# A change to a kernel

A Trainium2 kernel in Tile. Each change is traced through the code before it is run; then its result is given, and at the end why.

## The inputs

The reference program's inputs, by name, type and shape:

~~~text
x: float32 [4, 128, 96, 96]
L0_conv_in_proj_w: float32 [512, 32]
L0_conv_in_proj_b: float32 [512]
L0_conv_dw_w: float32 [256, 1, 5]
L0_conv_ssm_in_w: float32 [32, 256]
L0_conv_ssm_delta_w: float32 [32, 256]
L0_conv_ssm_delta_b: float32 [32]
L0_conv_ssm_b_w: float32 [32, 256]
L0_conv_ssm_b_b: float32 [32]
L0_conv_ssm_c_w: float32 [32, 256]
L0_conv_ssm_c_b: float32 [32]
L0_conv_ssm_d: float32 [32]
L0_conv_ssm_out_w: float32 [256, 32]
L0_conv_mix_w: float32 [256, 64]
L0_conv_mix_b: float32 [256]
L0_conv_out_proj_w: float32 [128, 256]
L0_conv_out_proj_b: float32 [128]
L0_conv_fuse_w: float32 [128, 512]
L0_conv_fuse_b: float32 [128]
~~~

## The kernel

This version passes the check below. Parts that the changes do not touch are left out, as marked.

~~~python
from contextlib import ExitStack
import concourse.bass as bass
import concourse.tile as tile
from concourse import mybir
from concourse._compat import with_exitstack
from concourse.masks import make_identity
F32 = mybir.dt.float32
I32 = mybir.dt.int32
AF = mybir.ActivationFunctionType
ALU = mybir.AluOpType
P = 128
B, DIM, HH, WW = 4, 128, 96, 96
L = HH * WW
HID, MH, K = 256, 32, 5
GN_GROUPS, GN_EPS = 32, 1e-5
DMIN, DMAX = 0.999, 0.9999
MID, HALF = 0.99945, 0.00044998
PAD = K // 2
R = 4
LN = 16
NS = HH // LN
N = LN * WW // R
M = WW // R
LAG = 6
UB = 8
NP = NS * R
# ... lines 27 to 36 left out
):
    nc = tc.nc
    wp = ctx.enter_context(tc.tile_pool(name="weights", bufs=1))
    big = ctx.enter_context(tc.tile_pool(name="big", bufs=1))
    sp = ctx.enter_context(tc.tile_pool(name="stats", bufs=2))
    ps = ctx.enter_context(tc.tile_pool(name="psum", bufs=1, space=bass.MemoryType.PSUM))
    dp = ctx.enter_context(tc.tile_pool(name="kept", bufs=1, space=bass.MemoryType.DRAM))
    acc = big.tile([P, HH, R, M], F32, name="acc")
    accf = acc.rearrange("p h r m -> p (h r m)")
    x_in = [big.tile([P, R, N + 1], F32, name=f"x_in{s}") for s in range(2)]
# ... lines 47 to 49 left out
        for order, dirs in (("V", ((0, 2), (1, 3))), ("H", ((2, 0), (3, 1))))
    ]
    units = []
    for ph, (b, order, dirs) in enumerate(phases):
        for st in range(NS):
# ... lines 55 to 70 left out
    NU = len(units)
    psum = ps.tile([P, 8, 512], F32, name="psum")
    SSM, TAPS, PROJ = 0, 0, (4, 5)
    FRONT = (7, 6, 2, 3)
    GATE = {True: (6, 4, 5, 7), False: (4, 7, 6, 5)}
    def plan(with_front):
        return (PROJ, FRONT[:2]) if with_front else (FRONT[:2], PROJ)
    def bank(i):
        return psum[:, i, :]
    def mm(o, col, lhsT, rhs, start, stop):
        r = slice(32 * col, 32 * col + 32)
        nc.tensor.matmul(o[r, : rhs.shape[-1]], lhsT, rhs, start=start, stop=stop,
                         skip_group_check=True)
    gmeans = wp.tile([P, 2, P], F32, name="gmean")
# ... lines 85 to 87 left out
    for base, step, mult in ((0, -per, 1), (per - 1, per, -1)):
# ... lines 89 to 97 left out
    for e in range(2):
        nc.gpsimd.tensor_copy(gmeans[:, 1, bass.ts(e, 64)], gmeans[:, 0, bass.ts(1 - e, 64)])
    gmask = wp.tile([P, 4], F32, name="gmask")
    nc.gpsimd.memset(gmask, 1.0)
    for base, step, mult in ((0, -MH, 1), (MH - 1, MH, -1)):
        nc.gpsimd.affine_select(
            out=gmask,
            in_=gmask,
# ... lines 106 to 111 left out
    SC = 384
    NSC = L // SC
    stats, free = {}, [FRONT[1]]
    def stats_of(b):
        if b not in stats:
            stats[b] = sp.tile([P, NSC, 6], F32, tag="bn", name=f"bn_{b}")
        return stats[b]
    def product(o, lhsT, rhs):
        for c in range(4):
            mm(o, c, lhsT[:, 32 * c : 32 * c + 32], rhs, True, True)
    def stats_finish(b):
        mv = sp.tile([P, 2], F32, tag="mv", name=f"mv_{b}")
        nc.vector.bn_aggr(mv, stats[b].rearrange("p c s -> p (c s)"))
        yield
        pm = bank(free[0])
        product(pm[:, 0:1], gmean, mv[:, 0:1])
        mean = sp.tile([P, 1], F32, tag="mean", name=f"mean_{b}")
        nc.vector.tensor_copy(mean, pm[:, 0:1])
        dev = sp.tile([P, 1], F32, tag="dev", name=f"dev_{b}")
        nc.vector.tensor_sub(dev, mv[:, 0:1], mean)
        ex = sp.tile([P, 1], F32, tag="ex", name=f"ex_{b}")
        nc.vector.scalar_tensor_tensor(ex, dev, dev, mv[:, 1:2], ALU.mult, ALU.add)
        gm4 = sp.tile([P, 4], F32, tag="gm4", name=f"gm4_{b}")
        nc.vector.tensor_scalar_mul(gm4, gmask, mean)
        yield
        pv = bank(free[0])
        for e in range(2):
            product(pv[:, e : e + 1], gmeans[:, e, :], ex)
        var = sp.tile([P, 2], F32, tag="var", name=f"var_{b}")
        nc.vector.tensor_scalar_add(var, pv[:, 0:2], GN_EPS)
        inv = sp.tile([P, 2], F32, tag="inv", name=f"inv_{b}")
        if b == b0:
            std = sp.tile([P, 2], F32, tag="err", name="std")
            nc.scalar.activation(std, var, AF.Sqrt)
            nc.scalar.activation(first_table, std[:, 0:1], AF.Silu)
            nc.vector.reciprocal(inv, std)
        else:
            bits = inv.bitcast(I32)
            nc.vector.tensor_single_scalar(bits, var.bitcast(I32), 1, ALU.logical_shift_right)
            nc.vector.tensor_scalar(bits, bits, -1.0, float(0x5F3759DF), ALU.mult, ALU.add)
            err = sp.tile([P, 2], F32, tag="err", name=f"err_{b}")
            for turn in range(3):
                if turn:
                    yield
                nc.gpsimd.tensor_mul(err, inv, inv)
                nc.gpsimd.tensor_mul(err, err, var)
                nc.gpsimd.tensor_scalar(err, err, -0.5, 1.5, ALU.mult, ALU.add)
                nc.gpsimd.tensor_mul(inv, inv, err)
        yield
        wns = sp.tile([P, 2, P], F32, tag="wn", name=f"wn_{b}")
        for e in range(2):
            nc.vector.tensor_scalar_mul(wns[:, e, :], w_in[:, e, :], inv[:, e : e + 1])
        wn = wns[:, 0, :]
        bn = sp.tile([P, 8], F32, tag="bnorm", name=f"bnorm_{b}")
        stats[b] = (wns, bn)
        yield
        pb = bank(free[0])
        product(pb[:, 0:4], wn, gm4)
        if b == b0:
            for g in range(4):
                for q in range(R):
                    mm(pb[:, 4 + g : 5 + g], q, wn[0:32, 32 * g : 32 * g + 32], mean[0:32, :], True, True)
            nc.vector.tensor_sub(bn, b_in, pb[:, 0:8])
        else:
            nc.vector.tensor_sub(bn[:, 0:4], b_in[:, 0:4], pb[:, 0:4])
            spread = sp.tile([P, 4], F32, tag="spread", name=f"spread_{b}")
            shift = sp.tile([P, 1], F32, tag="shift", name=f"shift_{b}")
            nc.vector.tensor_copy(shift, pb[:, 0:1])
            nc.vector.tensor_scalar_mul(spread, gmask, shift)
            yield
            pq = bank(free[0])
            for q in range(R):
                mm(pq[:, 0:4], q, id32, spread, True, True)
            nc.vector.tensor_sub(bn[:, 4:8], b_in[:, 4:8], pq[:, 0:4])
        nc.vector.tensor_scalar_mul(bn[:, 2:4], bn[:, 2:4], 0.5)
    def half(s):
        return slice(64 * s, 64 * s + 64)
    def fresh(step):
        return step * UB < NU and step % NS < NS // 2
    def load_front(step, s, r, q):
        if fresh(step):
            un = units[step * UB + s]
            nc.sync.dma_start(
                x_in[s][r, q, :], xs[un["b"], un["lay"], r, q, bass.ds(un["st"] * N, N + 1)]
            )
    def gate_at(un):
        return (un["p"] + PAD) % R, (un["p"] + PAD) // R
    def mirror(n):
        return None if n % NP < NP // 2 else NP - 1 - n % NP
    def load_gate(i):
        if i < NU and mirror(i // 2) is None:
            un = units[i]
            q, _ = gate_at(un)
            nc.sync.dma_start(
                x_in[un["s"]][half(1 - un["s"]), q, :],
                xs[un["b"], un["lay"], half(1 - un["s"]), q, bass.ds(un["st"] * N, N + 1)],
            )
    def load(src, name, queue=nc.sync):
        t = wp.tile(list(src.shape), F32, tag=name, name=name)
        queue.dma_start(t, src)
        return t
    def load_x(chunks):
        for c, n in chunks:
            nc.sync.dma_start(accf[:, bass.ds(c * SC, n * SC)], xr[b0, :, bass.ds(c * SC, n * SC)])
            for e in range(c, c + n):
                nc.vector.bn_stats(stats_of(b0)[:, e, :], accf[:, bass.ts(e, SC)])
    b0 = phases[0][0]
    mid = wp.tile([P, 1], F32, name="mid")
    nc.gpsimd.memset(mid, MID)
    first_table = wp.tile([P, 1], F32, name="first_table")
    nc.gpsimd.memset(first_table, 1.0)
    nc.scalar.activation(first_table, first_table, AF.Sqrt)
    w_small = load(small, "small", nc.scalar)
    load_x([(0, 1), (1, 1), (2, 1), (3, 2), (5, 2), (7, 3), (10, 4), (14, 4), (18, 4), (22, 2)])
    w_out_fuse = load(fuse, "fuse")
    w_main = load(main, "main")
    for s in range(2):
        load_front(0, s, half(s), slice(0, R))
    for i in range(UB):
        load_gate(i)
    w_dw = w_small[:, 0:64].rearrange("p (s g m) -> p s g m", s=2, g=4)
    b_in, w_tap, b_proj = w_small[:, 64:72], w_small[:, 72:77], w_small[:, 77:79]
    d_sb, b_mix, b_out, b_fuse = (w_small[:, a:b] for a, b in ((79, 80), (80, 82), (82, 83), (83, 84)))
    w_out = w_out_fuse[:, 0:HID]
    w_fuse = w_out_fuse[:, HID : HID + 4 * P].rearrange("p (d c) -> p d c", d=4)
    w_mix = w_out_fuse[:, HID + 4 * P :].rearrange("p (j c) -> p j c", j=2)
    w_in, w_proj = (
        w_main[:, bass.ts(e, HID)].rearrange("p (j c) -> p j c", j=2) for e in range(2)
    )
    w_so = w_main[:, bass.ts(2, HID)]
    def less_of(p):
        return 1 if p < 2 else 0
    def less_rows(s, p):
        low = 64 * ((less_of(p) + s + 1) % 2)
        return slice(low, low + 64)
    band = wp.tile([P, 2, R, 4, 32], F32, name="band")
    less = wp.tile([P, R, 4, 32], F32, name="less")
    w_fin = wp.tile([P, 4, 2, P], F32, name="w_fin")
    b_fin = wp.tile([P, 1], F32, name="b_fin")
    id32 = wp.tile([P, 32], F32, name="id32")
    ident = wp.tile([P, P], F32, name="ident")
    make_identity(nc, ident)
    for q in range(R):
        r = slice(32 * q, 32 * q + 32)
        nc.gpsimd.tensor_copy(id32[r, :], ident[r, r])
    for s in range(2):
        for p in range(R):
            for k in range(2):
                r, to = slice(0, P), band[:, s, p]
                if k == less_of(p):
                    r, to = less_rows(s, p), less[:, p]
                m = R * k - p + R - 1
                shape = [r.stop - r.start, 4, 32]
                nc.gpsimd.tensor_mul(
                    to[r],
                    id32[r].unsqueeze(1).broadcast_to(shape),
# ... lines 268 to 273 left out
    wk = ctx.enter_context(tc.tile_pool(name="work", bufs=2))
    gates = [wk.tile([P, 2, 2, N], F32, tag=f"gate{e}", bufs=1, name=f"gate{e}") for e in range(2)]
    kept = [
        [dp.tile([P, 2, 2, N], F32, tag=f"kept{e}_{m}", name=f"kept{e}_{m}") for m in range(NP // 2 - 2)]
# ... lines 278 to 280 left out
    def chunks_of(t):
        un = units[2 * t]
        b, k = un["b"] + 1, t % R
        if un["order"] == "V" and b < B and k > 1:
            return [(b, un["st"] * R + 2 * (k - 2) + e) for e in range(2)]
        return []
    def load_chunks(t):
        for b, c in chunks_of(t):
            chunks[b, c] = wk.tile([P, SC], F32, tag="xs", bufs=4, name=f"xs_{b}_{c}")
            nc.sync.dma_start(chunks[b, c], xr[b, :, bass.ts(c, SC)])
    def stats_chunks(t):
        for b, c in chunks_of(t):
            nc.vector.bn_stats(stats_of(b)[:, c, :], chunks.pop((b, c)))
    sils = {}
    kept_sil = [
        [
            [
                dp.tile([P, 2, 2, N + 1], F32, tag=f"sil{e}_{st}_{g}", name=f"sil{e}_{st}_{g}")
# ... lines 299 to 303 left out
    ]
    def front(i, banks):
        for _ in front_parts(i, banks):
            pass
    def front_parts(i, banks, half=False):
        step, g = divmod(i, R)
        if step * UB >= NU:
            return
        st = step % NS
# ... lines 313 to 317 left out
        elif g == 0 and fresh(step):
            sils[step] = wk.tile([P, 2, 2, 4, N + 1], F32, tag="sil", name=f"sil_{step}")
# ... lines 320 to 324 left out
        after_front(step, g)
    def edges(step, g, j, engine):
        sil = sils[step]
        if j == 0:
            for s in range(2):
                engine.memset(sil[64 * s : 64 * s + 64, s, 0, g, 0:1], 0.0)
        elif g < 2:
            engine.memset(sil[:, :, 1, g, 0:1], 0.0)
    def after_front(step, g):
        for s in range(2):
            load_front(step + 1, s, slice(64 * s + 32, 64 * s + 64), slice(g, g + 1))
        if g == R - 1:
            for s in range(2):
                load_front(step + 1, s, slice(64 * s, 64 * s + 32), slice(0, R))
        if step % NS < NS // 2 - 1:
            to_keep.append((step, g))
        if step > 1:
            keep_silu(1)
    to_keep = []
    def keep_silu(n):
        for step, g in to_keep[:n]:
            nc.sync.dma_start(kept_sil[step // NS % 2][step % NS][g], sils[step][:, :, :, g, :])
        del to_keep[:n]
    def load_silu(step, gs):
        if 0 in gs:
            sils[step] = wk.tile([P, 2, 2, 4, N + 1], F32, tag="sil", name=f"sil_{step}")
        for g in gs:
            nc.sync.dma_start(
                sils[step][:, :, :, g, :], kept_sil[step // NS % 2][NS - 1 - step % NS][g]
            )
    def in_proj(step, g, s, j, bk):
        wn = stats[units[step * UB]["b"]][0]
        r = slice(64 * s + 32 * j, 64 * s + 32 * j + 32)
        for c in range(4):
            m, q = (c, g) if j else (g, R - 1 - c if s else c)
            mm(bank(bk), c, wn[r, s, 32 * m : 32 * m + 32], x_in[s][r, q, :], True, True)
    def silu(step, g, s, j, bk):
        bn = stats[units[step * UB]["b"]][1]
        nc.scalar.activation(
            sils[step][:, s, j, g, :],
            bank(bk)[:, : N + 1],
            AF.Silu,
            bias=bn[:, 1:2] if j else bn[:, 4 + g : 5 + g],
        )
    def compute_front(step, g, banks, half=False):
        parts = [(s, j) for s in range(2) for j in range(2)]
        for s, j in parts:
            in_proj(step, g, s, j, banks[2 * s + j])
        yield
        for s, j in parts:
            silu(step, g, s, j, banks[2 * s + j])
            if half and (s, j) == (0, 1):
                yield
    def gate(bi, s, j, to):
        un = units[bi]
        q, off = gate_at(un)
        r = slice(64 * (1 - s) + 32 * j, 64 * (1 - s) + 32 * j + 32)
        nc.tensor.matmul(bank(to)[:, :N], stats[un["b"]][0][r, s, :], x_in[s][r, q, off : off + N],
                         start=True, stop=True)
    turning = (6, 0, 2)
    def ssm(bi, s):
        k = bi - NU + 8 + s
        return turning[k % 3] if bi >= NU - 8 else SSM + 2 * s
    def out_of(bi, s, j):
        z = tbs[bi]
        r = slice(64 * j + 32 * s, 64 * j + 32 * s + 32)
        nc.tensor.matmul(bank(ssm(bi, s) + j)[:, :N], w_so[r, bass.ts(j, P)], z[r, :],
                         start=bi not in seeded, stop=True, skip_group_check=True)
    seeded = set()
    def under(bi, s):
        seeded.add(bi)
        nc.scalar.copy(psum[:, ssm(bi, s) : ssm(bi, s) + 2, :N], us[bi][:, s])
    def sigmoids(bi, to):
        bn = stats[units[bi]["b"]][1]
        n = bi // 2
        gv = gates[n % 2]
        for s in range(2):
            for j in (1, 0) if s and to == GATE[False] else (0, 1):
                nc.scalar.activation(
                    gv[:, s, j, :],
                    bank(to[2 * s + j])[:, :N],
                    AF.Tanh,
                    bias=bn[:, 2 + j : 3 + j],
                    scale=0.5,
                )
            load_gate(bi + s + UB)
        if n % NP < NP // 2 - 2:
            nc.sync.dma_start(kept[n // NP % 2][n % NP], gv)
    old_gates = {}
    def load_kept(n):
        m = mirror(n)
        if n < NU // 2 - R and m is not None and m < NP // 2 - 2:
            old_gates[n] = gates[m % 2]
            nc.sync.dma_start(old_gates[n], kept[n // NP % 2][m])
    def load_last(t):
        n = NU // 2 - R
        if t == n:
            lasts.append(wk.tile([P, 2, 2, 4, N + 1], F32, tag="sil", name="last_gates"))
        for e in ((0, 1), (), (2,), (3,))[t - n]:
            old_gates[n + e] = lasts[0][:, :, :, e, :N]
            nc.sync.dma_start(old_gates[n + e], kept[n // NP % 2][mirror(n + e)])
    lasts = []
    def gates_and_out(bi, with_front):
        to = GATE[with_front] if bi else (4, 5, 7, 6)
        if bi == 0:
            for s in range(2):
                for j in range(2):
                    out_of(bi, s, j)
            for s in range(2):
                for j in range(2):
                    gate(bi, s, j, to[2 * s + j])
            sigmoids(bi, to)
            return
        gate(bi, 0, 0, to[0])
        gate(bi, 0, 1, to[1])
        if with_front:
            gate(bi, 1, 0, to[2])
            out_of(bi, 1, 0)
            out_of(bi, 0, 0)
            out_of(bi, 0, 1)
            out_of(bi, 1, 1)
            gate(bi, 1, 1, to[3])
        else:
            out_of(bi, 1, 0)
            gate(bi, 1, 0, to[2])
            out_of(bi, 1, 1)
            out_of(bi, 0, 1)
            out_of(bi, 0, 0)
            gate(bi, 1, 1, to[3])
        sigmoids(bi, to)
    def gating(bi, s):
        v = units[bi + s]["v"] = us[bi][:, s]
        m = mirror(bi // 2)
        if m is None:
            g = gates[bi // 2 % 2][:, s]
        else:
            g = old_gates.get(bi // 2, gates[m % 2])[:, 1 - s, :, ::-1]
        pz = psum[:, ssm(bi, s) : ssm(bi, s) + 2, :N]
        if bi == 0 and s == 0:
            for e in range(2):
                pe = psum[:, SSM + 2 * e : SSM + 2 * e + 2, :N]
                nc.vector.tensor_add(pe, pe, us[bi][:, e])
        elif bi and bi not in seeded:
            nc.vector.tensor_add(pz, pz, v)
        nc.vector.scalar_tensor_tensor(v, g, 1.0, pz, ALU.add, ALU.mult)
    us = {}
    def columns(step, sil, k):
        if fresh(step):
            return sil[..., k : k + N]
        return sil[..., 1 - k : 1 - k + N][..., ::-1]
    def blocks(step):
        return [sils[step][:, s if fresh(step) else 1 - s, 0] for s in range(2)]
    def conv(i, banks):
        step, p = units[i]["step"], units[i]["p"]
        sil, k, b0 = blocks(step), less_of(p), min(banks)
        for s in range(2):
            for g in range(4):
                mm(bank(b0 + s), g, band[:, s, p, g, :], columns(step, sil[s][:, g, :], 1 - k),
                   True, False)
    def conv_less(i, banks):
        step, p = units[i]["step"], units[i]["p"]
        sil, k, b0 = blocks(step), less_of(p), min(banks)
        for g in range(4):
            for s in range(2):
                r = less_rows(s, p)
                mm(bank(b0 + s), g, less[r, p, g, :], columns(step, sil[s][r, g, :], k),
                   False, True)
        if banks == PROJ:
            for s in range(2):
                nc.scalar.copy(us[i][:, s, 0, :], bank(b0 + s)[:, :N])
        else:
            nc.scalar.copy(us[i][:, :, 0, :], psum[:, b0 : b0 + 2, :N])
    def new_u(i):
        us[i] = wk.tile([P, 2, 2, N], F32, tag="u", bufs=LAG + 2, name=f"u_{units[i]['id']}")
    def taps(i, ks, first=None):
        un = units[i]
        step = un["step"]
        sil = sils[step][:, :, 1] if fresh(step) else sils[step][:, ::-1, 1, ::-1]
        part = psum[:, TAPS : TAPS + 2, :N]
        for k in ks:
            off, q = divmod(un["p"] + k, R)
            src = columns(step, sil[:, :, q, :], off)
            if k == 0 and first:
                first.tensor_scalar_mul(part, src, w_tap[:, 0:1])
            elif k == 0:
                nc.scalar.activation(part, src, AF.Copy, scale=w_tap[:, 0:1])
            else:
                nc.vector.scalar_tensor_tensor(
                    us[i][:, :, 1, :] if k == K - 1 else part,
                    src,
                    w_tap[:, k : k + 1],
                    part,
                    ALU.mult,
                    ALU.add,
                )
    scans, tbs, tms = {}, {}, {}
    qb, qc, qa, qs = (slice(MH * i, MH * (i + 1)) for i in range(4))
    def proj(i, banks, apart=False):
        step, p = units[i]["step"], units[i]["p"]
        if step not in scans:
            t0 = wk.tile([P, N, R], F32, tag="t0", name=f"t0_{step}")
            scans[step] = t0.rearrange("p n r -> p r n")
        ta = scans[step]
        tb = tbs[i] = wk.tile([P, N], F32, tag="t1", bufs=LAG + 1, name=f"t1_{units[i]['id']}")
        turns = [(e, j) for j in ((1, 0) if i else (0, 1)) for e in range(2)]
        apart = apart or not i
        for e, j in sorted(turns) if apart and i else turns:
            if i == 0 and (e, j) == (0, 0):
                first = front_parts(R, (5, 4, 2, 3), half=True)
                next(first)
                next(first)
                first_tap(2)
                for _ in first:
                    pass
            for c, cols in enumerate(((qb, qb, qa, qa), (qs, qs, qc, qc))[e]):
                first, end = (j == 0, j == 1) if apart else (j == 1, j == 0)
                mm(bank(banks[e]), c, w_proj[:, j, cols], us[i][:, c % 2, j, :], first, end)
        pa, pb = (bank(bk)[:, :N] for bk in banks)
        tm = tms[i] = wk.tile([P, N], F32, tag="tm", name=f"tm_{units[i]['id']}")
        nc.scalar.activation(tm, pa, AF.Tanh, bias=b_proj[:, 0:1])
        nc.scalar.copy(tb[0:64, :], pb[0:64, :])
        if i == NU - 2:
            nc.scalar.activation(
                ta[64:P, p, :], tm[64:P, :], AF.Identity, bias=mid[64:P, :], scale=HALF
            )
        nc.scalar.activation(tb[64:P, :], pb[64:P, :], AF.Tanh, bias=b_proj[64:P, 1:2])
        if i < NU - 2:
            nc.gpsimd.tensor_scalar(*decay(i))
        nc.gpsimd.tensor_mul(ta[0:64, p, :], tb[0:64, :], tm[0:64, :])
    def decay(i):
        a = scans[units[i]["step"]][64:P, units[i]["p"], :]
        return (a, tms[i][64:P, :], HALF, MID, ALU.mult, ALU.add)
    def scale_s(i):
        s = tbs[i][0:64, :]
        nc.scalar.activation(s, s, AF.Copy, scale=d_sb[0:64, 0:1])
    def first_tap(i):
        if i < NU:
            taps(i, range(1))
    def scan(step, part):
        ta = scans[step]
        seq = ta.rearrange("p r n -> p (n r)")
        r = bass.ts(part, R * N // 2)
        if part:
            init = ta[64:P, R - 1, N // 2 - 1 : N // 2]
        elif units[step * UB]["st"] == 0:
            init = 0.0
        else:
            init = scans[step - 1][64:P, R - 1, N - 1 : N]
        nc.vector.tensor_tensor_scan(
            seq[64:P, r], seq[64:P, r], seq[0:64, r], init, ALU.mult, ALU.add
        )
    def outputs(i, copy=nc.gpsimd.tensor_copy, engine=nc.gpsimd, r=slice(0, N)):
        ta, tb, p = scans[units[i]["step"]], tbs[i], units[i]["p"]
        engine.tensor_mul(ta[0:64, p, r], tb[64:P, r], ta[64:P, p, r])
        engine.tensor_add(tb[0:64, r], ta[0:64, p, r], tb[0:64, r])
        if copy:
            copy(tb[64:P, :], tb[0:64, :])
    done, reload = [], []
    def send():
        for b, r in done:
            nc.sync.dma_start(out[b, :, r], accf[:, r])
            if b + 1 < B:
                reload.append((b + 1, r))
        done.clear()
    def accumulate(bu, bk, adder=nc.gpsimd, last=False):
        b, s, p, st = bu["b"], bu["s"], bu["p"], bu["st"]
        py = bank(bk)
        direct = last and (s == 1 or bu["order"] == "H")
        for j in range(2):
            for c in range(4):
                mm(py, c, w_fin[:, bu["dir"], j, 32 * c : 32 * c + 32], bu["v"][:, j, :],
                   j == 0, j == 1)
        y = py[:, :N]
        if not direct:
            ys = wk.tile([P, N], F32, tag="ys", bufs=4, name=f"ys_{bu['id']}")
            if s == 0 and bu["order"] == "H":
                nc.scalar.activation(ys, y, AF.Identity, bias=b_fin)
            else:
                nc.scalar.copy(ys, y)
            y = ys
        if s == 1:
            y, p, st = y[:, ::-1], R - 1 - p, NS - 1 - st
        if bu["order"] == "V":
            part = acc.rearrange("p (m q) r c -> p m q r c", q=R)[
                :, :, p, :, bass.ds(st * LN // R, LN // R)
            ]
            y = y.rearrange("p (c r m) -> p m r c", r=R, m=M)
        else:
            part = acc[:, bass.ts(st, LN), p, :]
            y = y.rearrange("p (h m) -> p h m", m=M)
        def add():
            if direct and s == 0:
                adder.scalar_tensor_tensor(part, y, b_fin, part, ALU.add, ALU.add)
            else:
                adder.tensor_add(part, y, part)
            if bu["order"] == "H" and bu["st"] >= NS // 2 and bu["p"] == R - 1:
                done.extend((b, bass.ts(2 * st + e, LN * WW // 2)) for e in range(2))
        return add
    later, soon = [], []
    waiting, held = [], []
    def recurrence(t):
        i, k = 2 * t, t % R
        if k < 2 and 0 <= t // R - 1 < NU // UB:
            scan(t // R - 1, k)
        if 0 <= i - 10 < NU:
            outputs(i - 10)
    def head_banks(t):
        return PROJ if t % 2 or t >= LAG else FRONT[1::-1]
    def pair(t):
        i, k, bi = 2 * t, t % R, 2 * (t - LAG)
        back = bi >= 0
        old = back and mirror(bi // 2) is not None
        late = bi > 2 and (bi - 2) % (NU // B) == 0
# ... lines 638 to 641 left out
        banks, w = plan(with_front or not back)
# ... lines 643 to 674 left out
        un = units[i]
        stats_chunks(t)
        ending = old and t % (2 * NP) > NP + NP // 2
        def stats_piece(at_end=False):
            if later and k > 1 and at_end == ending and t % (2 * NP) not in (27, 39):
                next(later[0], None)
# ... lines 681 to 686 left out
        for add in held:
            add()
        held.clear()
        if waiting:
            add = accumulate(waiting.pop(0), w[0], *final)
            if late:
                held.append(add)
# ... lines 694 to 700 left out
        if ahead:
            accumulate(waiting.pop(0), w[1], *final)()
            free[0] = w[0]
            stats_piece()
# ... lines 705 to 721 left out
        if back:
            if k == 2 and t + 1 < NU // 2:
                soon.append(bi // 2 + 2)
            else:
                load_kept(bi // 2 + 2)
            if waiting:
                add = accumulate(waiting.pop(0), w[1])
                if late:
                    held.append(add)
                else:
                    add()
            first_tap(i + 2)
        if t == NU // 2 - 1:
            for s in range(2):
                under(bi + 2, s)
        if t == NU // 2 - 1:
            outputs(i - 8, None)
        if ending:
            free[0] = FRONT[0]
            stats_piece(True)
        proj(i, PROJ if back else banks, between)
        if not old and t > 0:
            scale_s(i - 2)
        if back:
            waiting.extend(units[bi : bi + 2])
        if t >= NU // 2 - 4:
            load_last(t)
        if bi > 0 and bi % (NU // B) == 0:
            send()
    def tail():
        first, end = NU // 2 - LAG, NU // 2
        wait = []
        def ssm_out(n):
            for s in range(2):
                for j in range(2):
                    out_of(2 * n, s, j)
        def z_copy(n):
            nc.scalar.copy(tbs[2 * n][64:P, :], tbs[2 * n][0:64, :])
        def gate_units(n):
            for s in range(2):
                gating(2 * n, s)
                under(2 * n + 2, s)
        def product(n, s, bk):
            if s == 0:
                accumulate(units[2 * n], bk)()
            else:
                wait.append(accumulate(units[2 * n + 1], bk, nc.vector, True))
        def add():
            wait.pop(0)()
            send()
        z_copy(first + 1)
        ssm_out(first)
        gate_units(first)
        adds = [accumulate(waiting.pop(0), bk) for bk in (4, 5)]
        scale_s(NU - 2)
        for part in range(2):
            scan(NU // UB - 1, part)
            outputs(2 * first + 4, None, r=bass.ts(part, N // 2))
        ssm_out(first + 1)
        outputs(2 * first + 8, None)
# ... lines 782 to 799 left out
        last = 2 * (end - 1)
        half = N // 2
        for s in range(2):
# ... lines 803 to 805 left out
            for e in range(2):
                r = bass.ts(e, half)
                pz = psum[:, ssm(last, s) : ssm(last, s) + 2, r]
                nc.vector.scalar_tensor_tensor(v[:, :, r], g[:, :, r], 1.0, pz, ALU.add, ALU.mult)
        spots = iter((5, 4, 2, 3, 7, 6))
        for i, s, e in ((-2, 1, 0), (-1, 0, 0), (-1, 0, 1), (-2, 1, 1), (-1, 1, 0), (-1, 1, 1)):
            i += NU // 2
            bu = units[2 * i + s]
            r = bass.ts(e, half)
            py = bank(next(spots))
            for j in range(2):
                for c in range(4):
                    mm(py, c, w_fin[:, bu["dir"], j, 32 * c : 32 * c + 32], us[2 * i][:, s, j, r],
                       j == 0, j == 1)
            y = py[:, :half]
            lines = bu["st"] * LN + e * LN // 2
            if s:
                lines = HH - lines - LN // 2
                y = y[:, ::-1]
            part = acc[:, bass.ds(lines, LN // 2), R - 1 - bu["p"] if s else bu["p"], :]
            y = y.rearrange("p (h m) -> p h m", m=M)
            if s:
                nc.vector.tensor_add(part, y, part)
            else:
                nc.vector.scalar_tensor_tensor(part, y, b_fin, part, ALU.add, ALU.add)
            if bu["p"] == R - 1:
                region = bass.ds(lines * WW, LN // 2 * WW)
                nc.sync.dma_start(out[bu["b"], :, region], accf[:, region])
    def start():
        w_of = wp.tile([P, 4, 2, P], F32, name="w_of")
        def filler(n):
            nc.tensor.matmul(
                bank(7)[:, :n], accf[:, bass.ds(10 * SC, P)], accf[:, bass.ds(10 * SC, n)],
                start=True, stop=True,
            )
        def outer(d, i, copy):
            for j in range(2):
                nc.tensor.matmul(
                    bank(i)[:, bass.ts(j, P)], w_out[:, bass.ts(j, P)], w_fuse[:, d, :],
                    start=True, stop=True,
                )
            copy(w_of[:, d].rearrange("p j c -> p (j c)"), bank(i)[:, : 2 * P])
        def inner(ds, i):
            for n, (d, j) in enumerate((d, j) for d in ds for j in range(2)):
                nc.tensor.matmul(
                    bank(i)[:, bass.ts(n, P)], w_mix[:, j, :], w_of[:, d, j, :],
                    start=True, stop=True,
                )
            to = w_fin[:, ds[0] : ds[-1] + 1].rearrange("p d j c -> p (d j c)")
            nc.vector.tensor_scalar_mul(to, bank(i), 0.5)
        pieces = stats_finish(b0)
        for n in (512, 512, 512):
            filler(n)
        next(pieces)
        for n in (512, 512):
            filler(n)
        next(pieces)
        outer(0, 0, nc.scalar.copy)
        outer(1, 1, nc.scalar.copy)
        next(pieces)
# ... lines 866 to 871 left out
        sils[0] = wk.tile([P, 2, 2, 4, N + 1], F32, tag="sil", name="sil_0")
        banks = ((2, 3), (6, 7), (0, 1), (4, 5)), ((2, 3), (6, 7), (4, 5), (2, 3))
        def burst(j, g):
            for s in range(2):
                in_proj(0, g, s, j, banks[j][g][s])
        def silus(j, g):
            for s in range(2):
                silu(0, g, s, j, banks[j][g][s])
            edges(0, g, j, nc.vector)
        def load_rows(j, r):
            for s in range(2):
                load_front(1, s, slice(64 * s + 32 * j, 64 * s + 32 * j + 32), r)
# ... lines 884 to 897 left out
        silus(0, 3)
        new_u(0)
        burst(1, 2)
        silus(1, 0)
        taps(0, (0,), nc.vector)
        burst(1, 3)
        load_rows(1, slice(1, R))
        silus(1, 1)
        taps(0, (1,))
        conv(0, head_banks(0))
        silus(1, 2)
        taps(0, (2,))
        silus(1, 3)
        conv_less(0, head_banks(0))
        taps(0, (3, 4))
        to_keep.extend((0, g) for g in range(R))
        keep_silu(R)
        pf = bank(3)
        terms = [(w_of[:, 0, j, :], b_mix[:, j : j + 1]) for j in range(2)] + [(w_fuse[:, 0, :], b_out)]
        for i, (lhsT, rhs) in enumerate(terms):
            nc.tensor.matmul(pf[:, 0:1], lhsT, rhs, start=(i == 0), stop=(i == len(terms) - 1))
        nc.scalar.activation(b_fin, pf[:, 0:1], AF.Identity, bias=b_fuse)
    with tc.manual_schedule(
        engines={
            nc.tensor.engine, nc.vector.engine, nc.scalar.engine, nc.gpsimd.engine, nc.sync.engine
        }
    ):
        start()
        for t in range(NU // 2):
            pair(t)
        tail()
_NAMES = ["xr", "xs", "small", "fuse", "main"]
def kernel(**inputs):
    import numpy as np
    import concourse.bacc as bacc
    from concourse.bass_utils import run_bass_kernel_spmd
    v = {k.removeprefix("L0_conv_"): np.asarray(a) for k, a in inputs.items()}
    x = v["x"]
    def halves(wT):
        return wT.reshape(2, P, -1).transpose(1, 0, 2)
    seq_h = x.reshape(B, DIM, L)
    seq_v = x.transpose(0, 1, 3, 2).reshape(B, DIM, L)
    seqs = np.stack([seq_v, seq_v[:, :, ::-1], seq_h, seq_h[:, :, ::-1]], axis=1)
    seqs[:, 1::2] = np.roll(seqs[:, 1::2], 64, axis=2)
    seqs = np.pad(seqs, ((0, 0), (0, 0), (0, 0), (PAD, PAD)))
    dw = np.pad(v["dw_w"].reshape(HID, K)[:P].reshape(4, 32, K), ((0, 0), (0, 0), (R - 1, R)))
    bb, cb, db = v["ssm_b_b"], v["ssm_c_b"], v["ssm_delta_b"]
    mix = np.zeros((P, 2, P), np.float32)
    for g in range(4):
        r = slice((g % 2) * 64, (g % 2) * 64 + 64)
        mix[r, g // 2, r] = v["mix_w"][g * 64 : (g + 1) * 64, :]
    w_in = v["in_proj_w"].reshape(4, P, 32).transpose(0, 2, 1).reshape(P, P)
    small = [
# ... lines 951 to 954 left out
        np.tile(v["in_proj_b"][:P].reshape(4, 32).T, (R, 1)),
        v["dw_w"].reshape(HID, K)[P:],
        np.concatenate([bb, bb, db, db]),
        np.concatenate([cb, cb, cb, cb]),
        np.tile(v["ssm_d"], 4),
# ... lines 960 to 963 left out
    fuse = [v["out_proj_w"], v["fuse_w"].reshape(DIM, 4, DIM).transpose(2, 1, 0), mix]
    main = [
# ... lines 966 to 972 left out
        np.tile(v["ssm_out_w"].T, (4, 1)),
# ... lines 974 to 984 left out
    for name in _NAMES:
        a = np.ascontiguousarray(laid[name])
        arrays[f"in_{name}"] = a
        args.append(
            nc.dram_tensor(
# ... lines 990 to 992 left out
    res = nc.dram_tensor("out_0", (B, DIM, L), F32, kind="ExternalOutput").ap()
# ... lines 994 to 999 left out
~~~

## The check

Each version is built for the chip and then run in the instruction-level simulator with its race detector on. The run must end, and the outputs must be finite and agree with the reference within bounds. A version can fail by a data race, a semaphore race, a deadlock, NaN or inf, wrong values, a read of memory that it has not written, or a refusal by the build. The simulator fills memory that was never written with NaN and refuses most reads of bytes that still belong to an earlier tile. Tile gives a tile its slot at its first write; tiles of one tag take their slots in the order in which the code first writes them, while other ready work may be reordered; a deadlock over slots is found when the kernel is built. The race detector takes semaphore waits and drains, with what follows from them, as order. Queue order serves between TensorE's matmuls and transposes, except in the row-tile case below; on another engine it does not order a compute instruction's write after an earlier compute instruction's read, whatever the distance. It also counts as data races, when nothing orders them, two engines on one PSUM bank and 32-partition quadrant, reads included; two matmuls from different row tiles of one tiling mode into one bank and quadrant; and two Pool instructions in which different Q7 cores both read or both write the same 16 partitions, the cores being counted from each operand's start partition. A wait on an engine's compute instruction covers its earlier compute instructions. Most reads of SBUF or PSUM bytes last written under another tensor's name are refused, padding included.

## Change 1, to the kernel above

~~~diff
--- before.py
+++ after.py
@@ -120,6 +120,8 @@
         for c in range(4):
             mm(o, c, lhsT[:, 32 * c : 32 * c + 32], rhs, True, True)
     def stats_finish(b):
+        if b != b0:
+            yield
         mv = sp.tile([P, 2], F32, tag="mv", name=f"mv_{b}")
         nc.vector.bn_aggr(mv, stats[b].rearrange("p c s -> p (c s)"))
         yield
@@ -127,6 +129,8 @@
         product(pm[:, 0:1], gmean, mv[:, 0:1])
         mean = sp.tile([P, 1], F32, tag="mean", name=f"mean_{b}")
         nc.vector.tensor_copy(mean, pm[:, 0:1])
+        if b != b0:
+            yield
         dev = sp.tile([P, 1], F32, tag="dev", name=f"dev_{b}")
         nc.vector.tensor_sub(dev, mv[:, 0:1], mean)
         ex = sp.tile([P, 1], F32, tag="ex", name=f"ex_{b}")
@@ -139,6 +143,8 @@
             product(pv[:, e : e + 1], gmeans[:, e, :], ex)
         var = sp.tile([P, 2], F32, tag="var", name=f"var_{b}")
         nc.vector.tensor_scalar_add(var, pv[:, 0:2], GN_EPS)
+        if b != b0:
+            yield
         inv = sp.tile([P, 2], F32, tag="inv", name=f"inv_{b}")
         if b == b0:
             std = sp.tile([P, 2], F32, tag="err", name="std")
@@ -153,11 +159,14 @@
             for turn in range(3):
                 if turn:
                     yield
+                    yield
                 nc.gpsimd.tensor_mul(err, inv, inv)
                 nc.gpsimd.tensor_mul(err, err, var)
                 nc.gpsimd.tensor_scalar(err, err, -0.5, 1.5, ALU.mult, ALU.add)
                 nc.gpsimd.tensor_mul(inv, inv, err)
         yield
+        if b != b0:
+            yield
         wns = sp.tile([P, 2, P], F32, tag="wn", name=f"wn_{b}")
         for e in range(2):
             nc.vector.tensor_scalar_mul(wns[:, e, :], w_in[:, e, :], inv[:, e : e + 1])
@@ -177,12 +186,14 @@
             spread = sp.tile([P, 4], F32, tag="spread", name=f"spread_{b}")
             shift = sp.tile([P, 1], F32, tag="shift", name=f"shift_{b}")
             nc.vector.tensor_copy(shift, pb[:, 0:1])
+            yield
             nc.vector.tensor_scalar_mul(spread, gmask, shift)
             yield
             pq = bank(free[0])
             for q in range(R):
                 mm(pq[:, 0:4], q, id32, spread, True, True)
             nc.vector.tensor_sub(bn[:, 4:8], b_in[:, 4:8], pq[:, 0:4])
+            yield
         nc.vector.tensor_scalar_mul(bn[:, 2:4], bn[:, 2:4], 0.5)
     def half(s):
         return slice(64 * s, 64 * s + 64)
@@ -215,6 +226,9 @@
             nc.sync.dma_start(accf[:, bass.ds(c * SC, n * SC)], xr[b0, :, bass.ds(c * SC, n * SC)])
             for e in range(c, c + n):
                 nc.vector.bn_stats(stats_of(b0)[:, e, :], accf[:, bass.ts(e, SC)])
+    rp = ctx.enter_context(tc.tile_pool(name="shared", bufs=1))
+    def shared():
+        return rp.tile([P, 16 * P], F32, tag="shared", name="shared")
     b0 = phases[0][0]
     mid = wp.tile([P, 1], F32, name="mid")
     nc.gpsimd.memset(mid, MID)
@@ -223,7 +237,8 @@
     nc.scalar.activation(first_table, first_table, AF.Sqrt)
     w_small = load(small, "small", nc.scalar)
     load_x([(0, 1), (1, 1), (2, 1), (3, 2), (5, 2), (7, 3), (10, 4), (14, 4), (18, 4), (22, 2)])
-    w_out_fuse = load(fuse, "fuse")
+    w_out_fuse = shared()
+    nc.sync.dma_start(w_out_fuse[:, 0 : 2 * HID + 4 * P], fuse)
     w_main = load(main, "main")
     for s in range(2):
         load_front(0, s, half(s), slice(0, R))
@@ -234,7 +249,8 @@
     d_sb, b_mix, b_out, b_fuse = (w_small[:, a:b] for a, b in ((79, 80), (80, 82), (82, 83), (83, 84)))
     w_out = w_out_fuse[:, 0:HID]
     w_fuse = w_out_fuse[:, HID : HID + 4 * P].rearrange("p (d c) -> p d c", d=4)
-    w_mix = w_out_fuse[:, HID + 4 * P :].rearrange("p (j c) -> p j c", j=2)
+    w_mix = w_out_fuse[:, HID + 4 * P : 2 * HID + 4 * P].rearrange("p (j c) -> p j c", j=2)
+    w_of = w_out_fuse[:, 2 * HID + 4 * P :].rearrange("p (d j c) -> p d j c", d=4, j=2)
     w_in, w_proj = (
         w_main[:, bass.ts(e, HID)].rearrange("p (j c) -> p j c", j=2) for e in range(2)
     )
@@ -353,16 +369,26 @@
                 sils[step][:, :, :, g, :], kept_sil[step // NS % 2][NS - 1 - step % NS][g]
             )
     def in_proj(step, g, s, j, bk):
+        for c in range(4):
+            in_proj_tile(step, g, s, j, bk, c)
+    def in_proj_tile(step, g, s, j, bk, c):
         wn = stats[units[step * UB]["b"]][0]
         r = slice(64 * s + 32 * j, 64 * s + 32 * j + 32)
-        for c in range(4):
-            m, q = (c, g) if j else (g, R - 1 - c if s else c)
-            mm(bank(bk), c, wn[r, s, 32 * m : 32 * m + 32], x_in[s][r, q, :], True, True)
+        m, q = (c, g) if j else (g, R - 1 - c if s else c)
+        mm(bank(bk), c, wn[r, s, 32 * m : 32 * m + 32], x_in[s][r, q, :], True, True)
     def silu(step, g, s, j, bk):
         bn = stats[units[step * UB]["b"]][1]
         nc.scalar.activation(
             sils[step][:, s, j, g, :],
             bank(bk)[:, : N + 1],
+            AF.Silu,
+            bias=bn[:, 1:2] if j else bn[:, 4 + g : 5 + g],
+        )
+    def silu_both(step, g, j, b0):
+        bn = stats[units[step * UB]["b"]][1]
+        nc.scalar.activation(
+            sils[step][:, :, j, g, :],
+            psum[:, b0 : b0 + 2, : N + 1],
             AF.Silu,
             bias=bn[:, 1:2] if j else bn[:, 4 + g : 5 + g],
         )
@@ -381,6 +407,12 @@
         r = slice(64 * (1 - s) + 32 * j, 64 * (1 - s) + 32 * j + 32)
         nc.tensor.matmul(bank(to)[:, :N], stats[un["b"]][0][r, s, :], x_in[s][r, q, off : off + N],
                          start=True, stop=True)
+    def gate_tile(n, s, j, to, c):
+        un = units[2 * n + s]
+        q, off = gate_at(un)
+        r = slice(64 * (1 - s) + 32 * j, 64 * (1 - s) + 32 * j + 32)
+        mm(bank(to), c, stats[un["b"]][0][r, s, bass.ts(c, 32)], x_in[s][r, q, off : off + N],
+           True, True)
     turning = (6, 0, 2)
     def ssm(bi, s):
         k = bi - NU + 8 + s
@@ -390,10 +422,27 @@
         r = slice(64 * j + 32 * s, 64 * j + 32 * s + 32)
         nc.tensor.matmul(bank(ssm(bi, s) + j)[:, :N], w_so[r, bass.ts(j, P)], z[r, :],
                          start=bi not in seeded, stop=True, skip_group_check=True)
+    def out_tile(bi, s, j, c):
+        r = slice(64 * j + 32 * s, 64 * j + 32 * s + 32)
+        mm(bank(ssm(bi, s) + j), c, w_so[r, bass.ds(j * P + 32 * c, 32)], tbs[bi][r, :], False, True)
     seeded = set()
     def under(bi, s):
         seeded.add(bi)
         nc.scalar.copy(psum[:, ssm(bi, s) : ssm(bi, s) + 2, :N], us[bi][:, s])
+    def tanh_one(n, to, s, j, bk):
+        bn = stats[units[2 * n]["b"]][1]
+        nc.scalar.activation(
+            to[:, s, j, :], bank(bk)[:, :N], AF.Tanh, bias=bn[:, 2 + j : 3 + j], scale=0.5
+        )
+    def tanh_both(n, to, j, b0):
+        bn = stats[units[2 * n]["b"]][1]
+        nc.scalar.activation(
+            to[:, :, j, :],
+            psum[:, b0 : b0 + 2, :N],
+            AF.Tanh,
+            bias=bn[:, 2 + j : 3 + j],
+            scale=0.5,
+        )
     def sigmoids(bi, to):
         bn = stats[units[bi]["b"]][1]
         n = bi // 2
@@ -411,11 +460,15 @@
         if n % NP < NP // 2 - 2:
             nc.sync.dma_start(kept[n // NP % 2][n % NP], gv)
     old_gates = {}
+    def tile_of(n):
+        m = mirror(n)
+        return gates[((n % NP if m is None else m) + n // NP) % 2]
     def load_kept(n):
         m = mirror(n)
+        if n % NP < 3 and NP <= n < NU // 2:
+            nc.sync.dma_start(tile_of(n), kept[n // NP % 2][n % NP])
         if n < NU // 2 - R and m is not None and m < NP // 2 - 2:
-            old_gates[n] = gates[m % 2]
-            nc.sync.dma_start(old_gates[n], kept[n // NP % 2][m])
+            nc.sync.dma_start(tile_of(n), kept[n // NP % 2][m])
     def load_last(t):
         n = NU // 2 - R
         if t == n:
@@ -456,9 +509,9 @@
         v = units[bi + s]["v"] = us[bi][:, s]
         m = mirror(bi // 2)
         if m is None:
-            g = gates[bi // 2 % 2][:, s]
+            g = tile_of(bi // 2)[:, s]
         else:
-            g = old_gates.get(bi // 2, gates[m % 2])[:, 1 - s, :, ::-1]
+            g = old_gates.get(bi // 2, tile_of(bi // 2))[:, 1 - s, :, ::-1]
         pz = psum[:, ssm(bi, s) : ssm(bi, s) + 2, :N]
         if bi == 0 and s == 0:
             for e in range(2):
@@ -494,6 +547,13 @@
                 nc.scalar.copy(us[i][:, s, 0, :], bank(b0 + s)[:, :N])
         else:
             nc.scalar.copy(us[i][:, :, 0, :], psum[:, b0 : b0 + 2, :N])
+    def less_both(i, banks):
+        step, p = units[i]["step"], units[i]["p"]
+        sil, k = blocks(step), less_of(p)
+        for g in range(4):
+            for s in range(2):
+                r = less_rows(s, p)
+                mm(bank(banks[s]), g, less[r, p, g, :], columns(step, sil[s][r, g, :], k), False, True)
     def new_u(i):
         us[i] = wk.tile([P, 2, 2, N], F32, tag="u", bufs=LAG + 2, name=f"u_{units[i]['id']}")
     def taps(i, ks, first=None):
@@ -748,6 +808,128 @@
             load_last(t)
         if bi > 0 and bi % (NU // B) == 0:
             send()
+    def pair_of_tiles(t):
+        i, k, n, end = 2 * t, t % R, t - LAG, NU // 2
+        bi, last = 2 * n, t == end - 1
+        cb, db = ((4, 5), (6, 7))[:: 1 if t % 2 == 0 else -1]
+        late = (n - 1) % (NP * 2) == 0
+        step, g = divmod(t + R, R)
+        fronted, gated = fresh(step), None
+        if mirror(n + 1) is None and (n + 1) % NP > 2:
+            gated = n + 1
+            to = tile_of(gated)
+        elif t % NP in (17, 18, 19) and t + LAG + 1 < end:
+            gated = t + LAG + 1
+            to = shared()[:, : 4 * N].rearrange("p (s j n) -> p s j n", s=2, j=2)
+        if not fronted:
+            front(t + R, None)
+        for e in soon:
+            load_kept(e)
+        soon.clear()
+        if t < end - 2:
+            send()
+        if len(reload) == 4 and (k == 1 or late):
+            for b, r in reload:
+                nc.sync.dma_start(accf[:, r], xr[b, :, r])
+            reload.clear()
+        if t == LAG + 2:
+            for j in (1, 0):
+                b0 = db[0] if j else SSM + 2
+                for c in range(4):
+                    for s in range(2):
+                        gate_tile(n, s, j, b0 + s, c)
+                tanh_both(n, tile_of(n), j, b0)
+            for s in range(2):
+                load_gate(bi + s + UB)
+        new_u(i)
+        taps(i, (1, 2))
+        piece = later and k > 1
+        if piece:
+            free[0] = SSM + 2
+            next(later[0], None)
+        taps(i, (3, 4))
+        if piece:
+            next(later[0], None)
+        under(bi, 1)
+        if t > LAG + 2:
+            scale_s(i - 4)
+        if k < 2:
+            scan(t // R - 1, k)
+        if k != 1:
+            outputs(i - 10)
+        for add in held:
+            add()
+        held.clear()
+        adds = [accumulate(waiting.pop(0), b, *((nc.vector, True) if last else ())) for b in db]
+        if late:
+            held.extend(adds)
+        else:
+            for add in adds:
+                add()
+        conv(i, cb)
+        under(bi, 0)
+        less_both(i, cb)
+        if k == 1:
+            outputs(i - 10)
+        stats_chunks(t)
+        for s, copy in enumerate((nc.scalar.copy, nc.scalar.copy if k < 2 else nc.vector.tensor_copy)):
+            copy(us[i][:, s, 0, :], bank(cb[s])[:, :N])
+        if fronted and g == 0:
+            sils[step] = wk.tile([P, 2, 2, 4, N + 1], F32, tag="sil", name=f"sil_{step}")
+        for j in (1, 0):
+            for c in range(4):
+                for s in range(2):
+                    if fronted:
+                        in_proj_tile(step, g, s, j, (cb, db)[j][s], c)
+                    elif gated is not None:
+                        gate_tile(gated, s, j, (cb, db)[j][s], c)
+                for e in range(2):
+                    out_tile(bi, 1 - j, e, c)
+        if fronted:
+            for s in range(2):
+                silu(step, g, s, 1, db[s])
+        elif gated is not None:
+            for s in range(2):
+                tanh_one(gated, to, s, 1, db[s])
+        gating(bi, 0)
+        first_tap(i + 2)
+        gating(bi, 1)
+        if fronted:
+            silu_both(step, g, 0, cb[0])
+            if step % NS == 0:
+                for j in range(2):
+                    edges(step, g, j, nc.gpsimd)
+            after_front(step, g)
+        elif gated is not None:
+            tanh_both(gated, to, 0, cb[0])
+            if gated % NP < NP // 2 - 2:
+                nc.sync.dma_start(kept[gated // NP % 2][gated % NP], to)
+            for s in range(2):
+                load_gate(2 * gated + s + UB)
+        if t % NP in (14, 15, 16, 17):
+            for s in range(2):
+                load_gate(2 * (t + 10) + s)
+        un = units[i]
+        if un["order"] == "V" and un["b"] + 1 < B and un["st"] == NS - 1 and k == R - 1:
+            later[:] = [stats_finish(un["b"] + 1)]
+        if t + 2 < end:
+            load_chunks(t + 2)
+        if k == 2 and not last:
+            soon.append(n + 2)
+        else:
+            load_kept(n + 2)
+        if last:
+            for s in range(2):
+                under(bi + 2, s)
+            outputs(i - 8, None)
+        proj(i, db, True)
+        if last:
+            scale_s(i - 2)
+        waiting.extend(units[bi : bi + 2])
+        if t >= end - 4:
+            load_last(t)
+        if n % (NP * 2) == 0:
+            send()
     def tail():
         first, end = NU // 2 - LAG, NU // 2
         wait = []
@@ -832,7 +1014,6 @@
                 region = bass.ds(lines * WW, LN // 2 * WW)
                 nc.sync.dma_start(out[bu["b"], :, region], accf[:, region])
     def start():
-        w_of = wp.tile([P, 4, 2, P], F32, name="w_of")
         def filler(n):
             nc.tensor.matmul(
                 bank(7)[:, :n], accf[:, bass.ds(10 * SC, P)], accf[:, bass.ds(10 * SC, n)],
@@ -923,8 +1104,10 @@
         }
     ):
         start()
-        for t in range(NU // 2):
+        for t in range(LAG + 2):
             pair(t)
+        for t in range(LAG + 2, NU // 2):
+            pair_of_tiles(t)
         tail()
 _NAMES = ["xr", "xs", "small", "fuse", "main"]
 def kernel(**inputs):
~~~

### Trace

1. The diff in order, no judgement.
   - `stats_finish`: extra `yield`s for `b != b0`.
   - `shared()`: pool of one 8 KiB slot. `w_out_fuse` and `w_of` become parts of its first tile.
   - `in_proj` is split; `silu_both`, `gate_tile`, `out_tile`, `tanh_one`, `tanh_both` and `less_both` are added.
   - `tile_of`: a new parity for `gates`; `load_kept` also loads the first three gates of later phases.
   - `pair_of_tiles`: banks `cb`/`db` from 4..7, taps on 0,1, `under` seeds on 0..3, statistics on `free[0] = SSM + 2`, which is bank 2.
   - `start` loses its `w_of`; the loop runs `pair` for t 0..7 and `pair_of_tiles` after that.

2. Constants. NS = 6, R = 4, so NP = 24. There are 8 phases of 48 units, so NU = 384 and NU // 2 = 192. N = 384 columns, and `in_proj` writes 385; both fit a bank of 512.

3. Shared slot. `fuse` has 256 + 512 + 256 = 1024 columns, equal to `2 * HID + 4 * P`. `w_of` takes the next 1024 and is written by `outer` before `inner` reads it, under the same tile. The old sum was 4 KiB plus 4 KiB, so there is no growth. The next `shared()` tile comes at t = 17, long after the bias matmuls of `start`. Its part `to`, the first `4 * N` columns, is fully written by three tanh instructions (`tanh_one` for s = 0, 1 at j = 1, then `tanh_both` for j = 0) before its DMA into `kept`. That closes it.

4. Does every gate tile hold the right gate? In phase 0, `gated` covers n = 3..11, and n = 2 is made at t = 8. For n = 24, 25, 26 the gates are made at t = 17, 18, 19 and kept; `load_kept(n + 2)` at n = 22, 23, 24 brings them back. `tile_of(24)` is `(0 + 1) % 2` = 1, and n = 22 has m = 1, also tile 1, read by `gating` before the load is issued. `tile_of(25)` is 0, as is n = 23 with m = 0. n = 27 takes tile 0 at n = 26, after n = 25 has used it. The order closes.

5. Gate inputs. At t = 14..17, `load_gate` for n = 24..27 fills q = 2, 3, 0, 1. The old users of those q values are gated 8, 9, 10, 11 at t = 13, 14, 15, 16. Each finished one trip earlier in code order, and Tile adds the wait.

6. Are the new statistics ready when they are read? `later` is set at t = 23. Trips with k > 1 then take two steps each: 26, 27, 30, 31, 34, 35, 38, 39, which is 16 steps. The generator for `b != b0` yields 15 times: start, bn_aggr, mean, gm4, var, two in each of turns 1 and 2, two after the turns, then after `stats[b]`, shift, spread and pq. Step 16 runs the final scaling. The first read is `gate_tile(48, ...)` at t = 41. That is exactly in time.

7. Row tiles. For a bank `cb[s]` or `db[s]`, `in_proj_tile` uses rows `64 * s + 32 * j`, one row tile per (s, j) bank; `gate_tile` uses `64 * (1 - s) + 32 * j`, again one. `out_tile(bi, s, e, c)` puts rows `64 * e + 32 * s` into bank `2 * s + e`: one per bank. `less_both` has one half per s. Between the uses of one bank, ScalarE or VectorE reads intervene, and Tile orders those. No two row tiles meet unordered.

8. Now the accumulation. `out_tile` calls `mm(..., False, True)`, so no start flag is ever given, and the sum must land on the seed that `under` wrote by `nc.scalar.copy`. The Trainium skill's PSUM page says that ScalarE and VectorE writes neither set nor clear the written bits, and that a matmul without `first_mm` overwrites where the bit is clear. So what leaves the bits set over columns 0..383 in banks 0..3?

9. Ordinary trip. `out_of` in `pair` with `start=True` wrote 384 columns and set the bits at those columns. At t = 8, `gate_tile` writes banks 2, 3 over 384 columns, again leaving them set. Taps on banks 0, 1 are VectorE or ScalarE writes and change nothing. An ordinary trip therefore adds onto the seed, and banks 0, 1 and 3 stay set.

10. A trip with a statistics piece. The code is `free[0] = SSM + 2`, `next(later[0], None)`, and `under(bi, 1)` comes later. Step 1 (t = 26) stops at the new first yield and step 2 does `bn_aggr`. Step 3, the first at t = 27, runs `product(pm[:, 0:1], gmean, mv[:, 0:1])`: four column tiles with start True on bank 2, covering all four quadrants.

11. The same page states that such a matmul clears the bits of the whole 2 KiB bank on each quadrant it writes, then sets them only at its output column. After step 3 the bits of bank 2 are clear for columns 1..383.

12. Does anything set them again before the sums? After the piece in t = 27 come `taps(i, (3, 4))` on banks 0, 1, the second `next` (VectorE only: dev, ex, gm4), then `under(bi, 1)`, a ScalarE copy. `accumulate`, `conv`, `less_both` and the gate or front matmuls use banks 4..7. The next TensorE write to bank 2 is `out_tile(bi, 1, 0, c)` with start False. It overwrites columns 1..383, and the seed `us[42][:, 1, 0]` is lost there.

13. Does `gating` add it back? `under` put `bi` into `seeded`, so `elif bi and bi not in seeded` skips the `tensor_add`. `scalar_tensor_tensor(v, g, 1.0, pz, ...)` therefore multiplies the gate by a sum without u. The result goes through `accumulate` into `acc` and the output, finite and wrong.

14. The same happens at t = 30 (pv, step 5), t = 38 (pb, step 13) and t = 39 (pq, step 15), and again 48 and 96 trips later. In each case block j = 0 of a whole reversed unit loses its u.

15. Other places, briefly. `b0` inside `pair_of_tiles` is a local of its own and does not touch the `b0` seen by `stats_finish`. PSUM reads and writes are by ScalarE, VectorE and TensorE only. The omitted lines of `tail` and `pair` are not needed for this finding.

16. Weighing. Slots, gate loads and row tiles close. The lost seed is certain on every schedule, since TensorE order fixes the clear before the accumulating matmuls, and it raises no error. The forecast is finite outputs that miss the reference.

Verdict before the run: it gives wrong values (chance of passing: 6 in 100).

### Result

The version produced NaN or inf.

~~~text
NonfiniteError: kept0_2_181 has 196608 nan elements, 100%
~~~

## Trying a fix

The message says that all 196608 = 128 * 2 * 2 * 384 elements of a `kept0_2` tile are NaN; `_181` is likely an added number. That is `kept[0][2]`, the gates of n = 2. `pair` stops at t = 7, so `sigmoids` keeps n = 0 and 1. The new block `if t == LAG + 2:` makes n = 2 but never sends it to `kept`, and `gated` begins at 3. The reversed half reads `kept[0][2]` for n = 21, where `mirror` gives 2. A repair can store that tile after both `tanh_both` calls, in the block that makes it. The fault of steps 10 to 14 is separate and real: the pieces clear written bits under bank 2's seed. They need a bank whose next matmul starts a group, and `cb[0]` is one because `conv` follows.

~~~diff
--- before.py
+++ after.py
@@ -840,4 +840,5 @@
                         gate_tile(n, s, j, b0 + s, c)
                 tanh_both(n, tile_of(n), j, b0)
+            nc.sync.dma_start(kept[n // NP % 2][n % NP], tile_of(n))
             for s in range(2):
                 load_gate(bi + s + UB)
@@ -846,5 +847,5 @@
         piece = later and k > 1
         if piece:
-            free[0] = SSM + 2
+            free[0] = cb[0]
             next(later[0], None)
         taps(i, (3, 4))
~~~

Both halves of n = 2 are written before the new DMA, and n = 21 then reads real gates. Every PSUM result of a statistics step is read before its next `yield`, both steps precede `conv`, and `conv` restarts `cb[0]` with start True, so bank 2 keeps its bits. The previous `proj` is read out by ScalarE, which Tile orders, and all these matmuls use 128 rows. The remaining risk is a further fault in left-out lines or in the reload order. Chance of passing: 82 in 100.

The patched version passed the check.

The run passed, so the store of n = 2 and the move to `cb[0]` are sound together in the simulator; the patched version was not run on a chip. The store cures the reported NaN. It is not proven that the check needed the second hunk. It leaves bank 2's bits alone, but gives up the spare bank: a piece waits for the previous `proj`'s readout and `conv` for the piece's. By the code `db[0]`, which `accumulate` restarts, would also serve; this was not run.

## Why change 1 failed

The deciding rule is the check's own: the simulator fills memory that was never written with NaN. In the passing kernel `sigmoids` made a gate and stored it in one call, by `nc.sync.dma_start(kept[n // NP % 2][n % NP], gv)` for every n % NP below 10, so the hand-over gate could not miss its store. After the change `kept[0][2]` has its first writer at t = 43, when n = 50 is gated, long after `load_kept(21)` at t = 25. By the code, a chip would multiply by whatever DRAM held there (not run).

The lost seed rests on the Trainium skill's PSUM page: a matmul with start True clears the written bits of its whole bank on the quadrants it writes, and ScalarE cannot set them again. In the passing kernel a unit that was not in `seeded` had no seed under its sums: `out_of` started the group and `gating` added u. No run shows that this second fault alone fails the check.

The trace in hindsight. Step 4 went wrong. It recorded "n = 2 is made at t = 8" and checked the `gates` parity, but assumed that a gate once made was also kept. Listing the writers of `kept[0][0..9]` shows it: `sigmoids` stores 0 and 1 in `pair`, the `gated` branch stores 3 to 9, and nothing stores 2 in that phase. Step 16 carried this over as closed gate loads and finite outputs. Step 4 also puts `load_kept(26)` at n = 24; that trip, t = 30, has k = 2, so `soon` defers the load to t = 31, before `gating` of n = 25, and this harms nothing.

Steps 8 to 14 forecast a lost seed in bank 2. The first run stopped on the NaN, whose read comes earlier in the code, at t = 25, than the product at t = 27. The patched version mends both places at once, so neither run shows whether the lost seed alone would have missed the reference. Step 16's "certain" holds for the clear by the PSUM page's rule. Step 14 overstates the loss a little: the bits stay set at the one to four columns that the statistics matmuls wrote last, so those columns of block j = 0 keep their u and only the others lose it.

To carry over. When a change replaces a helper that computed and also stored a value, list every index of the stored array with its new writer, the index of the hand-over trip above all, before its first reader.
